# A change to a kernel

A Trainium2 kernel in Tile. Each change is traced through the code before it is run; then its result is given, and at the end why.

## The inputs

From the reference program:

~~~python
kernel_name = 'mk_gnn_resnorm_d2_gnn_r8_8beab9'
~~~

The reference program's inputs, by name, type and shape:

~~~text
x: float32 [6250, 128]
src: int32 [100000]
dst: int32 [100000]
edge_attr_16: float32 [100000, 16]
L0_gnn_W1: float32 [272, 128]
L0_gnn_b1: float32 [128]
L0_gnn_W2: float32 [128, 128]
L0_gnn_b2: float32 [128]
L0_gnn_W3: float32 [256, 128]
L0_gnn_b3: float32 [128]
L0_gnn_W4: float32 [128, 128]
L0_gnn_b4: float32 [128]
L1_gnn_eps: float32 []
L1_gnn_W1: float32 [128, 128]
L1_gnn_b1: float32 [128]
L1_gnn_W2: float32 [128, 128]
L1_gnn_b2: float32 [128]
L1_gnn_gamma: float32 [128]
L1_gnn_beta: float32 [128]
~~~

## The kernel

This version passes the check below. Parts that the changes do not touch are left out, as marked.

~~~python
from contextlib import ExitStack
import concourse.bass as bass
import concourse.tile as tile
from concourse import mybir
from concourse._compat import with_exitstack
F32 = mybir.dt.float32
F16 = mybir.dt.float16
BF16 = mybir.dt.bfloat16
I32 = mybir.dt.int32
AF = mybir.ActivationFunctionType
OP = mybir.AluOpType
AX = mybir.AxisListType
PSUM = bass.MemoryType.PSUM
DRAM = bass.MemoryType.DRAM
N = 6250
E = 100000
D = 128
DE = 16
NB = 49
NS = 196
EP = NS * 512
LO = 32
WS = 96
WT = 72
NQ = 32 * (NS - 1) + WS
RING = 1536
NC = 13
TB = 125
TC = 500
EPS = 1e-5
KW = 5
NW = 1250
NWB = 10
SL = 880
SN = 1776
FAR = 8192
TAIL = 80 * 1279 + SN - SL - E
NJ = 25
CJ = 250
HS = 1024.0
QS = 16.0
TOP = 65000.0
EC = 7168
NEC = EP // EC
def dram_ap(ap, offset, pattern):
    return bass.AP(tensor=ap.tensor, offset=ap.offset + offset, ap=pattern)
@with_exitstack
def gnn_kernel(ctx, tc, xT, x, srcT, dstT, dstF, sd, efT, ef, src, dst,
# ... lines 49 to 51 left out
    cst = ctx.enter_context(tc.tile_pool(name="cst", bufs=1))
    dr = ctx.enter_context(tc.tile_pool(name="dr", bufs=1, space=DRAM))
    zT = cst.tile([128, N], F32, name="zT")
    flag = cst.tile([1, 1], I32, name="flag")
    w23 = cst.tile([128, D], F32, name="w23")
    b23 = cst.tile([3, D], F32, name="b23")
    b1s = cst.tile([3, 4, D], BF16, name="b1s")
    b4s = cst.tile([3, 4, D], BF16, name="b4s")
    c2s = cst.tile([3, 4, D], BF16, name="c2s")
    bs = cst.tile([3, 1, D], BF16, name="bs")
    ones3 = cst.tile([3, 128], BF16, name="ones3")
    PD = dr.tile([N, D], F32, name="PD")
    X1D = dr.tile([N, D], F32, name="X1D")
    def bcast(ap, n, name, pool=cst, parts=128):
        t = pool.tile([parts, n], F32, name=name)
        nc.scalar.dma_start(t, dram_ap(ap, 0, [[0, parts], [1, n]]))
        return t
    def col(ap, name):
        t = cst.tile([128, 1], F32, name=name)
        nc.scalar.dma_start(t, dram_ap(ap, 0, [[1, 128], [1, 1]]))
        return t
    def weight(ap, name, pool=cst):
        t = pool.tile([128, D], F32, name=name)
        nc.scalar.dma_start(t, ap)
        return t
    pi = cst.tile([128, 1], I32, name="pi")
    nc.gpsimd.iota(pi, pattern=[[0, 1]], base=0, channel_multiplier=1)
    ji = cst.tile([128, 128], I32, name="ji")
    nc.gpsimd.iota(ji, pattern=[[1, 128]], base=0, channel_multiplier=0)
    jf = cst.tile([128, 128], F32, name="jf")
    pf = cst.tile([128, 1], F32, name="pf")
    ident = cst.tile([128, 128], F32, name="ident")
    onesf = cst.tile([128, 1], F32, name="onesf")
    epsc = cst.tile([128, 1], F32, name="epsc")
    w1ab = cst.tile([128, 2, D], F32, name="w1ab")
    w3s = cst.tile([128, 2, D], F32, name="w3s")
    epc = cst.tile([128, 1], F32, name="epc")
    ope = cst.tile([128, 1], F32, name="ope")
    shared = {}
    w4s = cst.tile([128, D], F32, name="w4s")
    v1s = cst.tile([128, D], F32, name="v1s")
    v2s = cst.tile([128, D], F32, name="v2s")
    gab = cst.tile([128, D], F32, name="gab")
    beb = cst.tile([128, D], F32, name="beb")
    def split3(tmp, sel, vs, os):
        n = len(vs)
        parts = [tmp.tile([3, D], BF16, name=f"part{n}{i}") for i in range(n)]
        accs = [tmp.tile([3, D], F32, name=f"acc{n}{i}") for i in range(n)]
# ... lines 100 to 112 left out
    def moments(pool, r, nb, m):
        st = pool.tile([128, 4, 6], F32, name="st_")
        mv = pool.tile([128, 4, 2], F32, name="mv")
        for j in range(nb):
            nc.vector.bn_stats(st[:m, j, :], r[:m, j, :])
        for j in range(nb):
            nc.vector.bn_aggr(mv[:m, j, :], st[:m, j, :])
        return mv
    def shift(mv, rs, nb, m):
        nc.vector.scalar_tensor_tensor(mv[:m, :nb, 0], mv[:m, :nb, 0], -1.0, rs[:m, :nb],
                                       op0=OP.mult, op1=OP.mult)
    def normal(dst_t, r, mv, rs, nb, m):
        for j in range(nb):
            nc.scalar.activation(dst_t[:m, j, :], r[:m, j, :], AF.Identity, bias=mv[:m, j, 0:1],
                                 scale=rs[:m, j:j + 1])
    def mlp0(c, wk, ps, sums, degree, h1=None):
        n0 = 512 * c
        n = min(512, N - n0)
        nb, m = (n + 127) // 128, min(128, n)
        xt = wk.tile([128, 512], F32, name="xt_")
        nc.sync.dma_start(xt[:, :n], xT[:, n0:n0 + n])
        xr = wk.tile([128, 4, D], F32, name="xr")
# ... lines 135 to 140 left out
        pu = ps.tile([128, 512], F32, name="mp")
        nc.tensor.matmul(pu[:, :n], w3s[:, 0, :], xt[:, :n], start=True, stop=False)
        nc.tensor.matmul(pu[:, :n], w23, sums(n0, n), start=False, stop=False)
        nc.tensor.matmul(pu[:, :n], bl, dg, start=False, stop=True)
        yield
        yield
        u = wk.tile([128, 512], F32, name="u")
        nc.scalar.activation(u[:, :n], pu[:, :n], AF.Silu, bias=shared["cols"][0])
        yield
        po = ps.tile([128, 4, D], F32, name="mp")
        nc.tensor.matmul(po[:m, :nb, :].rearrange("p a b -> p (a b)"), ones3[:, :m],
                         b4s[:, :nb, :].rearrange("p a b -> p (a b)"), start=True, stop=False)
        for j in range(nb):
            nc.tensor.matmul(po[:m, j, :], u[:, 128 * j:128 * j + m], w4s, start=False, stop=(j == nb - 1))
        yield
        yield
# ... lines 157 to 162 left out
        v = wk.tile([128, 4], F32, name="v_")
        y = wk.tile([128, 4], F32, name="y_")
        q = wk.tile([128, 4], F32, name="q_")
# ... lines 166 to 184 left out
        x1 = wk.tile([128, 4, D], F32, name="u")
        normal(x1, r, mv, y, nb, m)
        nc.scalar.dma_start(X1D[n0:n0 + n, :].rearrange("(a p) f -> p a f", p=m), x1[:m, :nb, :])
        yield
        if h1 is not None:
            b = 4 * c
            nc.scalar.activation(h1[:m, 0, b:b + nb, :], x1[:m, :nb, :], AF.Copy, scale=HS)
        yield
        pt = ps.tile([128, 512], F32, name="mp")
        for j in range(nb):
            nc.tensor.transpose(pt[:, 128 * j:128 * j + m], x1[:m, j, :], ident[:m, :m])
        yield
        if h1 is not None:
            nc.vector.scalar_tensor_tensor(h1[:m, 1, b:b + nb, :], x1[:m, :nb, :], HS,
                                           h1[:m, 0, b:b + nb, :], op0=OP.mult, op1=OP.subtract)
        yield
        zc = zT[:, n0:n0 + n]
        nc.vector.scalar_tensor_tensor(zc, pt[:, :n], ope, zc, op0=OP.mult, op1=OP.add)
    def mlp1(c, wk, ps):
        n0 = TC * c
        n = min(TC, N - n0)
        nb = n // TB
        def view(ap):
            return ap[n0:n0 + n, :].rearrange("(a p) f -> p a f", p=TB)
        xs = wk.tile([TB, 4, D], F32, name="xs")
        nc.sync.dma_start(xs[:, :nb, :], view(X1D))
        yield
        pu = ps.tile([128, 512], F32, name="mu")
        nc.tensor.matmul(pu[:, :n], v1s, zT[:, n0:n0 + n], start=True, stop=True)
        u = wk.tile([128, 512], F32, name="w")
        nc.scalar.activation(u[:, :n], pu[:, :n], AF.Relu, bias=shared["cols"][1])
        yield
        po = ps.tile([TB, 4, D], F32, name="mo")
        nc.tensor.matmul(po[:, :nb, :].rearrange("p a b -> p (a b)"), ones3[:, :TB],
                         c2s[:, :nb, :].rearrange("p a b -> p (a b)"), start=True, stop=False)
        for j in range(nb):
            nc.tensor.matmul(po[:, j, :], u[:, TB * j:TB * (j + 1)], v2s, start=False, stop=(j == nb - 1))
        r = wk.tile([TB, 4, D], F32, name="r")
        nc.vector.tensor_add(r[:, :nb, :], po[:, :nb, :], xs[:, :nb, :])
        mv = moments(wk, r, nb, TB)
        rs = wk.tile([128, 4], F32, name="rs")
# ... lines 226 to 228 left out
        g = wk.tile([TB, 4, D], F32, name="g")
# ... lines 230 to 234 left out
        nc.gpsimd.tensor_tensor(gv, gv, beb[:TB, None, :].to_broadcast([TB, nb, D]), op=OP.add)
        nc.vector.scalar_tensor_tensor(gv, gv, 0.0, xs[:, :nb, :], op0=OP.max, op1=OP.add)
        mv = moments(wk, g, nb, TB)
        rs = wk.tile([128, 4], F32, name="rs")
# ... lines 239 to 241 left out
        y = wk.tile([TB, 4, D], F32, name="y")
# ... lines 243 to 245 left out
    def windows():
        AD = dr.tile([NJ, 128, NB * CJ], F16, name="AD")
        QD = dr.tile([NQ, 2, D], F16, name="QD")
        ED = dr.tile([NEC, 2 * DE, EC], F16, name="ED")
        WD = dr.tile([2 * DE, 2, D], F16, name="WD")
        RD = dr.tile([EP], F16, name="RD")
        lab = cst.tile([128, NWB * 128], F16, name="lab")
        low = cst.tile([128, NWB * 128], F16, name="low")
        nod = cst.tile([128, NWB * 128], F16, name="nod")
        relw = cst.tile([128, NS * 4], F32, name="relw")
        srcs = cst.tile([128, EP // 128], I32, name="srcs")
        ok = cst.tile([128, 32], F32, name="ok")
        with tc.tile_pool(name="tmp", bufs=1) as tmp, tc.tile_pool(name="pro", bufs=3) as pro, \
                tc.tile_pool(name="prop", bufs=3, space=PSUM) as prop:
            nc.sync.dma_start(w1ab, dram_ap(W1, 0, [[D, 128], [128 * D, 2], [1, D]]))
            dshift = []
            for k in (0, 1, 128):
                t = tmp.tile([98, 1024], I32, name=f"dst{k}")
                nc.scalar.dma_start(t, dram_ap(dstF, SL + k, [[1024, 98], [1, 1024]]))
                dshift.append(t)
            dstr, dstn, dstm = dshift
            xts = []
            for k in range(NC):
                n0, n1 = 512 * k, min(512 * (k + 1), N)
                xt = pro.tile([128, 512], F32, name="xt", bufs=NC)
                nc.sync.dma_start(xt[:, :n1 - n0], xT[:, n0:n1])
                xts.append(xt)
            rows3 = [bcast(v, D, f"row{k}", tmp, 3) for k, v in enumerate((b1, b4, c2))]
            wc = tmp.tile([2 * DE, D], F32, name="wc")
            for k in range(2):
                nc.scalar.dma_start(wc[DE * k:DE * (k + 1)], W1[256:272, :])
            nc.scalar.dma_start(srcs, srcT)
            dsts = tmp.tile([128, EP // 128], I32, name="dsts")
            nc.scalar.dma_start(dsts, dstT)
            sbase = tmp.tile([98, 2, 512], I32, name="sbase")
            nc.gpsimd.iota(sbase, pattern=[[32, 2], [0, 512]], base=-LO, channel_multiplier=64)
            tbase = tmp.tile([98, 8, 128], I32, name="tbase")
            nc.gpsimd.iota(tbase, pattern=[[8, 8], [0, 128]], base=-LO, channel_multiplier=64)
            wbase = tmp.tile([128, NS * 4], I32, name="wbase")
# ... lines 285 to 291 left out
            zq = tmp.tile([128, 2, D], F16, name="zq")
            nc.vector.memset(zq, 0.0)
            nc.vector.tensor_scalar(ident, jf, pf, None, op0=OP.is_equal)
            relh = tmp.tile([98, 1024], F16, name="relh")
            nc.vector.tensor_tensor(relh, dstr, sbase.rearrange("p a b -> p (a b)"), op=OP.subtract)
            nc.sync.dma_start(dram_ap(RD, 0, [[1024, 98], [1, 1024]]), relh)
            sel = cst.tile([3, 3], F32, name="sel")
# ... lines 299 to 302 left out
            ws = tmp.tile([2 * DE, 2, D], F16, name="ws")
# ... lines 304 to 306 left out
            for k in range(NC):
                n0, n = 512 * k, min(512, N - 512 * k)
                nb, m = (n + 127) // 128, min(128, n)
                pp = prop.tile([128, 4, D], F32, name="pp")
                for j in range(nb):
                    nc.tensor.matmul(pp[:m, j, :], xts[k][:, 128 * j:128 * j + m], w1ab[:, 0, :],
                                     start=True, stop=True)
                pt = pro.tile([128, 4, D], F32, name="pt")
                if k % 2:
                    nc.vector.tensor_copy(pt[:m, :nb, :], pp[:m, :nb, :])
                else:
                    nc.scalar.activation(pt[:m, :nb, :], pp[:m, :nb, :], AF.Copy)
                nc.sync.dma_start(PD[n0:n0 + n, :].rearrange("(a p) f -> p a f", p=m), pt[:m, :nb, :])
# ... lines 320 to 323 left out
            relt = tmp.tile([98, 1024], F32, name="relt")
            nc.vector.tensor_tensor(relt, dstr, tbase.rearrange("p a b -> p (a b)"), op=OP.subtract)
            inlo = tmp.tile([98, 1024], F32, name="inlo")
            nc.vector.tensor_scalar(inlo, relt, 0.0, None, op0=OP.is_ge)
            inside = tmp.tile([98, 1024], F16, name="inside")
# ... lines 329 to 335 left out
        def pool(name, bufs, stack=main, **k):
            return stack.enter_context(tc.tile_pool(name=name, bufs=bufs, **k))
        fx, wk, ld, ed, ac = pool("fx", 1), pool("wk", 1), pool("ld", 3), pool("ed", 2), pool("ac", 4)
        pmp = pool("pmp", 1, space=PSUM)
        eps_ = pool("eps", 1, psum, space=PSUM)
        h1 = fx.tile([128, 2, NB, D], F16, name="h1")
        sT = fx.tile([128, RING], F32, name="sT")
        qws = [fx.tile([128, 2, 2 * D], F16, name=f"qw{k}") for k in range(3)]
        ohb = [fx.tile([128, 4, WS], F32, name=f"oh{k}") for k in range(2)]
        jh = fx.tile([128, 128, 2], F16, name="jh")
        lh = fx.tile([128, NB * KW, 2], F16, name="lh")
        j5 = fx.tile([128, KW], F16, name="j5")
        oneh = fx.tile([128, 3], F16, name="oneh")
        b3c, c1c, b2c = shared["cols"] = col(b3, "b3c"), col(c1, "c1c"), col(b2, "b2c")
        running = []
        def tick():
            while running:
                try:
                    next(running[0])
                    return
                except StopIteration:
                    running.pop(0)
        def qpart(c):
            n0 = 512 * c
            n = min(512, N - n0)
            nb, m = (n + 127) // 128, min(128, n)
            xq = wk.tile([128, 512], F32, name="xt_")
            nc.sync.dma_start(xq[:, :n], xT[:, n0:n0 + n])
            yield
            yield
            pq = pmp.tile([128, 4, D], F32, name="mp")
            nc.tensor.matmul(pq[:m, :nb, :].rearrange("p a b -> p (a b)"), ones3[:, :m],
                             b1s[:, :nb, :].rearrange("p a b -> p (a b)"), start=True, stop=False)
            for j in range(nb):
                nc.tensor.matmul(pq[:m, j, :], xq[:, 128 * j:128 * j + m], w1ab[:, 1, :], start=False,
                                 stop=(j == nb - 1))
            yield
            yield
            qh = wk.tile([128, 4, 2, D], F16, name="xr")
            nc.scalar.activation(qh[:m, :nb, 0, :], pq[:m, :nb, :], AF.Copy, scale=QS)
            yield
            sq = wk.tile([128, 4, D], F16, name="u")
# ... lines 378 to 384 left out
        def epart(p):
            ew = wk.tile([128, EC // 8], F32, name="xt_")
# ... lines 387 to 389 left out
            eh = wk.tile([128, EC // 8], F16, name="xr")
            nc.scalar.activation(eh, ew, AF.Copy)
            yield
            el = wk.tile([128, EC // 8], F16, name="u")
# ... lines 394 to 399 left out
        def weights():
            nc.sync.dma_start(epc, dram_ap(eps, 0, [[0, 128], [1, 1]]))
            nc.sync.dma_start(w3s, dram_ap(W3, 0, [[D, 128], [128 * D, 2], [1, D]]))
            w2s = wk.tile([128, D], F32, name="u")
# ... lines 404 to 411 left out
            pw = pmp.tile([128, 4, D], F32, name="mp")
            nc.tensor.transpose(pw[:, 0, :], w2s, ident)
            yield
            w2T = wk.tile([128, D], F32, name="xr")
            nc.vector.tensor_copy(w2T, pw[:, 0, :])
            yield
            pw = pmp.tile([128, 4, D], F32, name="mp")
            nc.tensor.matmul(pw[:, 0, :], w2T, w3s[:, 1, :], start=True, stop=True)
            nc.tensor.matmul(pw[:3, 1, :], b2c.to_broadcast([128, 3]), w3s[:, 1, :], start=True, stop=True)
            yield
            nc.vector.tensor_copy(w23, pw[:, 0, :])
            nc.vector.tensor_copy(b23, pw[:3, 1, :])
            yield
            b23r = wk.tile([3, D], F32, name="b23r")
# ... lines 426 to 428 left out
        def degree(n0, n):
            w0 = n0 // KW
            w1 = min(-(-(n0 + n) // KW), NW)
            nw = w1 - w0
            on = ed.tile([128, 104, KW], F16, name="dg", bufs=1)
# ... lines 434 to 436 left out
            pd = pmp.tile([3, 512], F32, name="mp")
            o = n0 - KW * w0
            nc.tensor.matmul(pd[:, :n], oneh, on.rearrange("p a b -> p (a b)")[:, o:o + n],
                             start=True, stop=True)
            yield
            dg = ed.tile([3, 512], BF16, name="dg", bufs=1)
            nc.scalar.activation(dg[:, :n], pd[:, :n], AF.Copy)
            yield bs[:, 0, :], dg[:, :n]
        LD = 2
        held, gts, ohs, pss = {}, {}, {}, {}
        def tiles_of(s):
            return 4 if s < NS - 1 else 2
        def load(q):
            if q * LD >= NS:
                return
            w = 512 * LD
            rb = ld.tile([WS, LD, 512], F16, name="rb")
            nc.sync.dma_start(rb.rearrange("p a b -> p (a b)"), dram_ap(RD, w * q, [[0, WS], [1, w]]))
            st = ld.tile([128, LD, 512], F16, name="st")
            p, o = divmod(w * q, EC)
            nc.sync.dma_start(st[WS:].rearrange("p a b -> p (a b)"), ED[p, :, o:o + w])
            qw = qws[q % 3]
            nc.sync.dma_start(qw[:WS], dram_ap(QD, 32 * LD * q * 2 * D, [[2 * D, WS], [64 * D, LD], [1, 2 * D]]))
            held[q] = qw, st, rb
        def place(s):
            if s >= NS:
                return
            q, k = divmod(s, LD)
            if k == 0:
                load(q + 2)
            qw, st, rb = held[q]
            n = 128 * tiles_of(s)
            nc.vector.tensor_scalar(st[:WS, k, :n], rb[:, k, :n], pf[:WS], None, op0=OP.is_equal)
        def gather(s):
            if s >= NS:
                return
            q, k = divmod(s, LD)
            qw, st, rb = held[q]
            nt = tiles_of(s)
            pm = eps_.tile([128, 4, D], F32, name="pm")
            for t in range(nt):
                for h in range(2):
                    nc.tensor.matmul(pm[:, t, :], st[:, k, 128 * t:128 * t + 128], qw[:, k, D * h:D * (h + 1)],
                                     start=(h == 0), stop=(h == 1))
            gt = ed.tile([128, 4, D], F32, name="gt", bufs=8)
# ... lines 482 to 487 left out
        def message(s):
            if s >= NS:
                return
            nt = tiles_of(s)
            oh = ohb[s % 2]
            nc.vector.tensor_tensor(oh[:, :nt, :WT], jf[:, None, :WT].to_broadcast([128, nt, WT]),
                                    relw[:, 4 * s:4 * s + nt, None].to_broadcast([128, nt, WT]),
                                    op=OP.is_equal)
            ohs[s] = oh
            nc.scalar.activation(gts[s][:, :nt, :], gts[s][:, :nt, :], AF.Silu)
        def gain_edges(s):
            if s < 0 or s >= NS:
                return
            nt = tiles_of(s)
            gt, oh = gts.pop(s), ohs.pop(s)
            ps = eps_.tile([128, WS], F32, name="ps", bufs=2)
            for t in range(nt):
                w = WS if t == 0 else WT
                nc.tensor.matmul(ps[:, 8 * t:8 * t + w], gt[:, t, :], oh[:, t, :w], start=(t == 0),
                                 stop=(t == nt - 1))
            pss[s] = ps
        def keep_edges(s):
            if s < 0 or s >= NS:
                return
            ps, nt = pss.pop(s), tiles_of(s)
            a, b = max(32 * s - LO, 0), min(32 * s - LO + 8 * (nt - 1) + WT, NC * 512)
            while a < b:
                e = min(b, (a // RING + 1) * RING)
                w = slice(a % RING, a % RING + e - a)
                o = a - 32 * s + LO
                nc.vector.tensor_add(sT[:, w], sT[:, w], ps[:, o:o + e - a])
                a = e
        AHEAD = 6
        def prepare():
# ... lines 522 to 524 left out
            nc.vector.memset(zT, 0.0)
            nc.vector.memset(h1[:, :, NB - 1, :], 0.0)
            nc.vector.tensor_copy(jh, ji[:, :, None].to_broadcast([128, 128, 2]))
            li = wk.tile([128, NB, KW], I32, name="u")
            nc.gpsimd.iota(li, pattern=[[1, NB], [NB, KW]], base=0, channel_multiplier=0)
            nc.vector.tensor_copy(
                lh, li.rearrange("p a b -> p (a b)")[:, :, None].to_broadcast([128, NB * KW, 2]))
            nc.vector.tensor_copy(j5, ji[:, :KW])
            nc.vector.memset(oneh, 1.0)
# ... lines 534 to 549 left out
        def step(s, between=()):
            nonlocal nextq, nexte
            if nexte < NEC and s >= 14 * nexte - 28:
                running.append(epart(nexte))
                nexte += 1
            if nextq < NC and s >= 16 * nextq - 30:
                running.append(qpart(nextq))
                nextq += 1
            gather(s + AHEAD)
            message(s)
            tick()
            place(s + AHEAD + 1)
            tick()
            gain_edges(s - 1)
            for f in between:
                f()
            tick()
            keep_edges(s - 1)
            tick()
        with tc.tile_pool(name="tmp2", bufs=1) as tmp:
            firsti = tmp.tile([128, NWB], I32, name="firsti")
            nc.gpsimd.iota(firsti, pattern=[[128 * KW, NWB]], base=0, channel_multiplier=KW)
            basei = tmp.tile([128, NWB], I32, name="basei")
            nc.gpsimd.iota(basei, pattern=[[128 * 80, NWB]], base=-SL, channel_multiplier=80)
            first = tmp.tile([128, NWB], F32, name="first")
            nc.vector.tensor_copy(first, firsti)
            cnt = tmp.tile([128, NWB], F32, name="cnt")
            base = tmp.tile([128, NWB], F32, name="base")
            nc.vector.tensor_copy(base, basei)
            starti = tmp.tile([128, NWB], I32, name="starti")
            kb = tmp.tile([128, NWB, 128, 2], I32, name="kb")
            def search(b):
                dw = tmp.tile([128, SN], I32, name="dw", bufs=2)
                nc.sync.dma_start(dw, dram_ap(dstF, 128 * 80 * b, [[80, 128], [1, SN]]))
                lt = tmp.tile([128, SN], F16, name="kn")
                nc.vector.tensor_scalar(lt, dw, first[:, b:b + 1], 0.0, op0=OP.is_lt, op1=OP.add,
                                        accum_out=cnt[:, b:b + 1])
            def fetch(b):
                nc.vector.tensor_scalar(starti[:, b:b + 1], cnt[:, b:b + 1], base[:, b:b + 1], float(E),
                                        op0=OP.add, op1=OP.min)
                nc.gpsimd.indirect_dma_start(
                    out=kb[:, b].rearrange("p a b -> p (a b)"), out_offset=None, in_=sd,
                    in_offset=bass.IndirectOffsetOnAxis(ap=starti[:, b:b + 1], axis=0))
            kk = {}
            def keys(b):
                if not kk:
                    kk["n"] = tmp.tile([128, NWB, 128], F32, name="kn")
                    kk["l"] = tmp.tile([128, NWB, 128], F32, name="dw", bufs=2)
                    kk["h"] = tmp.tile([128, NWB, 128], I32, name="dw", bufs=2)
                kn, hi, kl = kk["n"], kk["h"], kk["l"]
                src_, dst_ = kb[:, b:b + 5, :, 0], kb[:, b:b + 5, :, 1]
                n5, h5, l5 = kn[:, b:b + 5], hi[:, b:b + 5], kl[:, b:b + 5]
                nc.vector.tensor_scalar(h5, src_, 7, None, op0=OP.logical_shift_right)
                nc.vector.scalar_tensor_tensor(l5, h5, -128.0, src_, op0=OP.mult, op1=OP.add)
                nc.vector.tensor_tensor(n5, dst_, first[:, b:b + 5, None].to_broadcast([128, 5, 128]),
                                        op=OP.subtract)
            def label(b):
                kn, hi = kk["n"], kk["h"]
                nc.vector.scalar_tensor_tensor(kn[:, b:b + 5], kn[:, b:b + 5], float(NB), hi[:, b:b + 5],
                                               op0=OP.mult, op1=OP.add)
            def turn(o, k):
                for b, nb in ((0, 4), (4, 4), (8, 2)):
                    pk = pmp.tile([128, 4, D], F32, name="mp")
                    for i in range(nb):
                        nc.tensor.transpose(pk[:, i, :], k[:, b + i, :], ident)
                    yield
                    yield
                    nc.vector.tensor_scalar(o[:, 128 * b:128 * (b + nb)],
                                            pk[:, :nb, :].rearrange("p a b -> p (a b)"), 2047.0, -1.0,
                                            op0=OP.min, op1=OP.max)
                    yield
            def finish_keys():
                yield from turn(low, kk["l"])
                yield from turn(nod, kk["n"])
                label(0)
                yield
                label(5)
                yield
                yield from turn(lab, kk["n"])
            running.append(weights())
            for b in range(NWB + 1):
                fs = []
                if b < NWB:
                    fs.append(lambda: search(b))
                if b > 0:
                    fs.append(lambda: fetch(b - 1))
                step(b, fs)
            S0 = NWB + 1
            step(S0, [lambda: keys(0), lambda: keys(5)])
            running.append(finish_keys())
            S0 += 1
            while running:
                step(S0)
                S0 += 1
        ap_ = pool("ap", 2, late)
        aps = pool("aps", 2, late, space=PSUM)
        A = {}
        def two(t, n):
            return t[:, None, :, :].to_broadcast([128, 5, n, 2])
        def key(t, w, n):
            v = t[:, w:w + 10].rearrange("p (g two) -> p g two", two=2)
            return v[:, :, None, :].to_broadcast([128, 5, n, 2])
        hot = {}
        def onehots(b):
            ol = ed.tile([128, 5, 128, 2], F16, name="ol")
            nc.vector.tensor_tensor(ol, two(jh, 128), key(low, 10 * b, 128), op=OP.is_equal)
            tick()
            ob = ed.tile([128, 5, NB * KW, 2], F16, name="ob")
            nc.vector.tensor_tensor(ob, two(lh, NB * KW), key(lab, 10 * b, NB * KW), op=OP.is_equal)
            hot[b] = ol, ob
        def count(b, i):
            j, bi = divmod(b, 5)
            if bi == 0 and i == 0:
                A[j] = ap_.tile([128, NB, CJ], F16, name="A")
            ol, ob = hot[b]
            pa = aps.tile([128, 2, 256], F32, name="pa")
            for k in range(2):
                nc.tensor.matmul(pa[:, k, :NB * KW], ol[:, i, :, k], ob[:, i, :, k], start=True, stop=True)
            o = 50 * bi + 10 * i
            nc.scalar.activation(
                A[j][:, :, o:o + 10].rearrange("p h (w k) -> p h w k", k=KW),
                pa[:, :, :NB * KW].rearrange("p w (h k) -> p h w k", k=KW), AF.Copy)
        gains = []
        def dense(pd, k, blocks, at, i0, i1):
            nb = len(blocks)
            for i in range(i0, min(i1, nb)):
                for h in range(2):
                    nc.tensor.matmul(pd[:, k, :], h1[:, h, blocks[i], :], at(blocks[i]),
                                     start=(i == 0 and h == 0), stop=(i == nb - 1 and h == 1))
        def gain(pd, j, nj):
            def f():
                z = zT[:, CJ * j:CJ * (j + nj)]
                nc.vector.scalar_tensor_tensor(z, pd[:, :nj, :].rearrange("p a b -> p (a b)"), 1.0 / HS, z,
                                               op0=OP.mult, op1=OP.add)
            gains.append(f)
        def drain(k=0):
            while len(gains) > k:
                gains.pop(0)()
        def row_items(j, nb):
            pd = []
            items = []
            for i in range(0, nb, 4):
                def f(i=i):
                    if i == 0:
                        drain(1)
                        pd.append(pmp.tile([128, 2, CJ], F32, name="pd", bufs=2))
                    dense(pd[0], 0, range(nb), lambda b: A[j][:, b, :], i, i + 4)
                    if i + 4 >= nb:
                        gain(pd[0], j, 1)
                items.append((j, f))
            return items
        def col_items(blocks, ready):
            items = []
            n = len(blocks) * CJ
            for j in range(0, ready, 2):
                nj = min(2, ready - j)
                at = []
                def g(j=j, nj=nj, at=at):
                    at.append(ac.tile([128, 2, 4, CJ], F16, name="at"))
                    nc.sync.dma_start(
                        at[0].rearrange("p a b c -> p a (b c)")[:, :nj, :n],
                        AD[j:j + nj, :, blocks[0] * CJ:blocks[0] * CJ + n].rearrange("a p b -> p a b"))
                def f(j=j, nj=nj, at=at):
                    drain(1)
                    pd = pmp.tile([128, 2, CJ], F32, name="pd", bufs=2)
                    for k in range(nj):
                        dense(pd, k, blocks, lambda b: at[0][:, k, b - blocks[0], :], 0, 4)
                    gain(pd, j, nj)
                items.append((g, f))
            return items
        rowq, colq, loaded, units, storeq = [], [], [], [], []
        done = dict(c=0, built=0)
        def dense_work(k):
            while k > 0 and (rowq or colq or loaded):
                while colq and len(loaded) < 4:
                    g, f = colq.pop(0)
                    g()
                    loaded.append(f)
                if rowq:
                    rowq.pop(0)[1]()
                    k -= 1
                elif loaded:
                    loaded.pop(0)()
                    k -= 2
        def stored(j):
            nb = min(4 * done["c"], NB)
            for b in range(nb, NB, 8):
                def f(b=b):
                    w = slice(b * CJ, min(b + 8, NB) * CJ)
                    nc.sync.dma_start(AD[j][:, w], A[j].rearrange("p a b -> p (a b)")[:, w])
                storeq.append(f)
            rowq.extend(row_items(j, nb))
            done["built"] = j + 1
        def store(n):
            while storeq and n > 0:
                storeq.pop(0)()
                n -= 1
        def finish(c):
            store(len(storeq))
            done["c"] = c + 1
            colq.extend(col_items(range(4 * c, min(4 * c + 4, NB)), done["built"]))
        def chunk(c):
            def sums(n0, n):
                return sT[:, n0 % RING:n0 % RING + n]
            def run():
                yield from mlp0(c, wk, pmp, sums, degree, h1)
                nc.vector.memset(sums(512 * c, 512), 0.0)
                finish(c)
            running.append(run())
        PACE, RATE = 0.85, 1.6
        nbatch, c, credit = 0, 0, 0.0
        for s in range(S0, NS + 1):
            if c < NC - 1 and 32 * (s - 1) - LO >= 512 * (c + 1):
                chunk(c)
                c += 1
            work = [drain, lambda: store(1)]
            k = min(len(units), 5)
            if nbatch < 125 and nbatch < PACE * (s - S0 + 1):
                work.append(lambda b=nbatch: onehots(b))
                units.extend((nbatch, i) for i in range(5))
                nbatch += 1
            credit = min(credit + RATE, 3.0)
            nd = max(int(credit), -(-len(rowq) // 5))
            credit -= nd
            for x_ in range(max(k, nd)):
                def f(x_=x_):
                    if x_ < k:
                        b, i = units.pop(0)
                        if b % 5 == 0 and i == 0:
                            store(len(storeq))
                            dense_work(sum(r[0] <= b // 5 - 2 for r in rowq))
                        count(b, i)
                        if b % 5 == 4 and i == 4:
                            stored(b // 5)
                    if x_ < nd:
                        dense_work(1)
                work.append(f)
            step(s, work)
        late.close()
        psum.close()
        chunk(NC - 1)
        while running:
            tick()
        dense_work(1000)
        drain()
        good = wk.tile([128, 32], F32, name="good")
        nc.vector.tensor_scalar(good, ok, TOP * TOP, None, op0=OP.is_le)
        tot = wk.tile([128, 4], F32, name="tot")
        nc.vector.tensor_copy(tot[:, :3], ok[:, :3])
        nc.vector.reduce_sum(tot[:, 3:4], good, axis=AX.X)
        p1 = pmp.tile([128, 512], F32, name="mp")
        nc.tensor.matmul(p1[:1, :4], onesf, tot, start=True, stop=True)
        for k, v in enumerate((E, EP, E, 128 * 32)):
            nc.vector.tensor_scalar(tot[:1, k:k + 1], p1[:1, k:k + 1], float(v), None, op0=OP.is_equal)
        nc.vector.tensor_mul(tot[:1, 0:2], tot[:1, 0:2], tot[:1, 2:4])
        nc.vector.tensor_mul(flag, tot[:1, 0:1], tot[:1, 1:2])
        main.close()
    def last():
        with tc.tile_pool(name="tk", bufs=3) as wk, tc.tile_pool(name="tp", bufs=2, space=PSUM) as ps:
            run = []
            for c in range(NC):
                run.append(mlp1(c, wk, ps))
                for g in list(run):
                    if next(g, run) is run:
                        run.remove(g)
            while run:
                for g in list(run):
                    if next(g, run) is run:
                        run.remove(g)
    TE = 125
    def general():
        AD = dr.tile([N + 128, 132], F32, name="AD")
        with tc.tile_pool(name="gn", bufs=1) as gn, tc.tile_pool(name="gps", bufs=1, space=PSUM) as gps:
            low = gn.tile([128, 128], F32, name="low")
            nc.vector.tensor_scalar(low, jf, pf, None, op0=OP.is_lt)
            dump = gn.tile([128, 1], F32, name="dump")
            nc.vector.tensor_scalar(dump, pf, float(N), None, op0=OP.add)
            w1c = gn.tile([DE, D], F32, name="w1c")
            nc.sync.dma_start(w1c, W1[256:272, :])
            zr = gn.tile([125, 51, 132], F32, name="zr")
            def scatter(layer):
                nc.vector.memset(zr, 0.0)
                nc.sync.dma_start(AD[0:N, :].rearrange("(p a) f -> p a f", p=125), zr[:, :50, :])
                nc.sync.dma_start(AD[N:N + 125, :], zr[:, 0, :])
                nc.sync.dma_start(AD[N + 125:N + 128, :], zr[:3, 0, :])
                with tc.For_i(0, E, TE) as e:
                    si = gn.tile([TE, 1], I32, name="si")
                    nc.sync.dma_start(si, src[bass.ds(e, TE)])
                    di = gn.tile([TE, 1], I32, name="di")
                    nc.sync.dma_start(di, dst[bass.ds(e, TE)])
                    dib = gn.tile([TE, TE], I32, name="dib")
                    nc.sync.dma_start(dib, dst[bass.ds(e, TE)].rearrange("e o -> o e").to_broadcast([TE, TE]))
                    df = gn.tile([TE, 1], F32, name="df")
                    nc.vector.tensor_copy(df, di)
                    same = gn.tile([TE, TE], F32, name="same")
                    nc.vector.tensor_scalar(same, dib, df, None, op0=OP.is_equal)
                    sl = gn.tile([TE, TE], F32, name="sl")
                    before = gn.tile([TE, 1], F32, name="before")
                    nc.vector.scalar_tensor_tensor(sl, same, 1.0, low[:TE, :TE], op0=OP.mult, op1=OP.mult,
                                                   accum_out=before)
                    first = gn.tile([TE, 1], F32, name="first")
                    nc.vector.tensor_scalar(first, before, 0.0, None, op0=OP.is_equal)
                    to = gn.tile([TE, 1], F32, name="to")
                    nc.vector.tensor_sub(to, df, dump[:TE])
                    toi = gn.tile([TE, 1], I32, name="toi")
                    nc.vector.scalar_tensor_tensor(toi, to, first, dump[:TE], op0=OP.mult, op1=OP.add)
                    m = gn.tile([TE, 132], F32, name="m")
                    nc.vector.memset(m, 1.0)
                    g = gn.tile([TE, D], F32, name="g_")
                    nc.gpsimd.indirect_dma_start(
                        out=g, out_offset=None, in_=PD if layer == 0 else X1D,
                        in_offset=bass.IndirectOffsetOnAxis(ap=si, axis=0))
                    if layer == 0:
                        g2 = gn.tile([TE, D], F32, name="g2")
# ... lines 864 to 866 left out
                        et = gn.tile([DE, TE], F32, name="et")
                        nc.sync.dma_start(et, ef[bass.ds(e, TE), :].rearrange("e f -> f e"))
                        pr = gps.tile([TE, D], F32, name="pr")
                        nc.tensor.matmul(pr, et, w1c, start=True, stop=True)
                        nc.vector.tensor_add(g, g, pr)
                        nc.vector.tensor_add(g, g, g2)
                        nc.scalar.activation(m[:, :D], g, AF.Silu)
                    else:
                        nc.vector.tensor_copy(m[:, :D], g)
                    pc = gps.tile([TE, 132], F32, name="pc")
                    nc.tensor.matmul(pc, same, m, start=True, stop=True)
                    old = gn.tile([TE, 132], F32, name="old")
                    nc.gpsimd.indirect_dma_start(
                        out=old, out_offset=None, in_=AD,
                        in_offset=bass.IndirectOffsetOnAxis(ap=toi, axis=0))
                    nc.vector.tensor_add(old, old, pc)
                    nc.gpsimd.indirect_dma_start(
                        out=AD, out_offset=bass.IndirectOffsetOnAxis(ap=toi, axis=0),
                        in_=old, in_offset=None)
                for b in range(NB):
                    n0 = 128 * b
                    m_ = min(128, N - n0)
                    ar = gn.tile([128, 132], F32, name="ar")
                    nc.sync.dma_start(ar[:m_], AD[n0:n0 + m_, :])
                    pt = gps.tile([128, 128], F32, name="ptr")
                    nc.tensor.transpose(pt[:, :m_], ar[:m_, :D], ident[:m_, :m_])
                    if layer == 0:
                        nc.vector.tensor_copy(sT[:, n0:n0 + m_], pt[:, :m_])
                    else:
                        nc.vector.tensor_add(zT[:, n0:n0 + m_], zT[:, n0:n0 + m_], pt[:, :m_])
                    if layer == 0:
                        pg = gps.tile([1, 128], F32, name="pg")
                        nc.tensor.transpose(pg[:, :m_], ar[:m_, D:D + 1], ident[:m_, :m_])
                        nc.vector.tensor_copy(deg[:, n0:n0 + m_], pg[:, :m_])
            deg = gn.tile([1, N], F32, name="deg")
            sT = gn.tile([128, N], F32, name="sT")
            QG = dr.tile([N, D], F32, name="QG")
            b1b = bcast(b1, D, "b1b", gn)
            for b in range(NB):
                n0 = 128 * b
                m_ = min(128, N - n0)
                xb = gn.tile([128, 128], F32, name="xb")
                nc.sync.dma_start(xb[:, :m_], xT[:, n0:n0 + m_])
                pq = gps.tile([128, D], F32, name="pc")
                nc.tensor.matmul(pq[:m_], xb[:, :m_], w1ab[:, 1, :], start=True, stop=True)
                qb = gn.tile([128, D], F32, name="qb")
                nc.vector.tensor_add(qb[:m_], pq[:m_], b1b[:m_])
# ... lines 914 to 916 left out
            for c in range(NC):
                for _ in mlp0(c, gn, gps, lambda n0, n: sT[:, n0:n0 + n],
                              lambda n0, n: [(b23[:1], deg[:, n0:n0 + n])]):
                    pass
            scatter(1)
        last()
    with tc.manual_schedule():
        windows()
        last()
    rv = nc.values_load(flag[0:1, 0:1], min_val=0, max_val=1)
    with tc.If(rv == 0):
        general()
def build(nc, shapes):
    args = [nc.dram_tensor(n, s, d, kind="ExternalInput").ap() for n, s, d in shapes]
    args.append(nc.dram_tensor("out_0_dram", (N, D), F32, kind="ExternalOutput").ap())
    with tile.TileContext(nc) as tc:
        gnn_kernel(tc, *args)
def lay_out(i):
# ... lines 935 to 937 left out
    def padded(a, n, v):
        return np.concatenate([a, np.full(n, v, a.dtype)])
    pad = EP - E
    efT = np.concatenate([ef.T, np.zeros((DE, pad), ef.dtype)], axis=1)
# ... lines 942 to 948 left out
    for n in ("W1", "b1", "W2", "b2", "W3", "b3", "W4", "b4"):
        a.append((n, c(i["L0_gnn_" + n])))
    a.append(("eps", np.asarray(i["L1_gnn_eps"]).reshape(1)))
    for n in ("W1", "b1", "W2", "b2", "gamma", "beta"):
        a.append(("L1_" + n, c(i["L1_gnn_" + n])))
    return a
def kernel(**inputs):
    import concourse.bacc as bacc
    from concourse.bass_utils import run_bass_kernel_spmd
    arrays = lay_out(inputs)
    nc = bacc.Bacc("TRN2", target_bir_lowering=False, num_devices=1)
    build(nc, [(n, a.shape, mybir.dt.from_np(a.dtype)) for n, a in arrays])
    r = run_bass_kernel_spmd(nc, [dict(arrays)], core_ids=[0])
    return r.results[0]["out_0_dram"]
~~~

## The check

Each version is built for the chip and then run in the instruction-level simulator with its race detector on. The run must end, and the outputs must be finite and agree with the reference within bounds. A version can fail by a data race, a semaphore race, a deadlock, NaN or inf, wrong values, a read of memory that it has not written, or a refusal by the build. The simulator fills memory that was never written with NaN and refuses most reads of bytes that still belong to an earlier tile. Tile gives a tile its slot at its first write; tiles of one tag take their slots in the order in which the code first writes them, while other ready work may be reordered; a deadlock over slots is found when the kernel is built.

## Change 1, to the kernel above

~~~diff
--- before.py
+++ after.py
@@ -670,12 +670,6 @@
                 A[j][:, :, o:o + 10].rearrange("p h (w k) -> p h w k", k=KW),
                 pa[:, :, :NB * KW].rearrange("p w (h k) -> p h w k", k=KW), AF.Copy)
         gains = []
-        def dense(pd, k, blocks, at, i0, i1):
-            nb = len(blocks)
-            for i in range(i0, min(i1, nb)):
-                for h in range(2):
-                    nc.tensor.matmul(pd[:, k, :], h1[:, h, blocks[i], :], at(blocks[i]),
-                                     start=(i == 0 and h == 0), stop=(i == nb - 1 and h == 1))
         def gain(pd, j, nj):
             def f():
                 z = zT[:, CJ * j:CJ * (j + nj)]
@@ -685,69 +679,75 @@
         def drain(k=0):
             while len(gains) > k:
                 gains.pop(0)()
-        def row_items(j, nb):
-            pd = []
-            items = []
-            for i in range(0, nb, 4):
-                def f(i=i):
-                    if i == 0:
-                        drain(1)
-                        pd.append(pmp.tile([128, 2, CJ], F32, name="pd", bufs=2))
-                    dense(pd[0], 0, range(nb), lambda b: A[j][:, b, :], i, i + 4)
-                    if i + 4 >= nb:
-                        gain(pd[0], j, 1)
-                items.append((j, f))
-            return items
-        def col_items(blocks, ready):
-            items = []
+        def pair(pd, k, b, at, first, last):
+            for h in range(2):
+                nc.tensor.matmul(pd[:, k, :], h1[:, h, b, :], at, start=(first and h == 0), stop=(last and h == 1))
+        def row(j, nb):
+            drain(1)
+            pd = pmp.tile([128, 2, CJ], F32, name="pd", bufs=2)
+            for b in range(nb):
+                pair(pd, 0, b, A[j][:, b, :], b == 0, b == nb - 1)
+                if b == nb - 1:
+                    gain(pd, j, 1)
+                yield
+        def column(j, nj, blocks):
+            store(j + nj - 1)
             n = len(blocks) * CJ
-            for j in range(0, ready, 2):
-                nj = min(2, ready - j)
-                at = []
-                def g(j=j, nj=nj, at=at):
-                    at.append(ac.tile([128, 2, 4, CJ], F16, name="at"))
-                    nc.sync.dma_start(
-                        at[0].rearrange("p a b c -> p a (b c)")[:, :nj, :n],
-                        AD[j:j + nj, :, blocks[0] * CJ:blocks[0] * CJ + n].rearrange("a p b -> p a b"))
-                def f(j=j, nj=nj, at=at):
-                    drain(1)
-                    pd = pmp.tile([128, 2, CJ], F32, name="pd", bufs=2)
-                    for k in range(nj):
-                        dense(pd, k, blocks, lambda b: at[0][:, k, b - blocks[0], :], 0, 4)
-                    gain(pd, j, nj)
-                items.append((g, f))
-            return items
+            at = ac.tile([128, 2, 4, CJ], F16, name="at")
+            nc.sync.dma_start(at.rearrange("p a b c -> p a (b c)")[:, :nj, :n],
+                              AD[j:j + nj, :, blocks[0] * CJ:blocks[0] * CJ + n].rearrange("a p b -> p a b"))
+            yield
+            drain(1)
+            pd = pmp.tile([128, 2, CJ], F32, name="pd", bufs=2)
+            for k in range(nj):
+                for i, b in enumerate(blocks):
+                    pair(pd, k, b, at[:, k, i, :], i == 0, b == blocks[-1])
+                    if k == nj - 1 and b == blocks[-1]:
+                        gain(pd, j, nj)
+                    yield
         rowq, colq, loaded, units, storeq = [], [], [], [], []
         done = dict(c=0, built=0)
-        def dense_work(k):
-            while k > 0 and (rowq or colq or loaded):
+        now = [None, None]
+        def dense(k):
+            while k > 0:
                 while colq and len(loaded) < 4:
-                    g, f = colq.pop(0)
-                    g()
-                    loaded.append(f)
-                if rowq:
-                    rowq.pop(0)[1]()
+                    g = colq.pop(0)
+                    next(g)
+                    loaded.append(g)
+                if now[1] is None:
+                    if rowq:
+                        now[:] = rowq.pop(0)
+                    elif loaded:
+                        now[:] = NJ, loaded.pop(0)
+                    else:
+                        return
+                if next(now[1], now) is now:
+                    now[1] = None
+                else:
                     k -= 1
-                elif loaded:
-                    loaded.pop(0)()
-                    k -= 2
         def stored(j):
             nb = min(4 * done["c"], NB)
-            for b in range(nb, NB, 8):
+            for b in range(nb, NB, PIECE):
                 def f(b=b):
-                    w = slice(b * CJ, min(b + 8, NB) * CJ)
+                    w = slice(b * CJ, min(b + PIECE, NB) * CJ)
                     nc.sync.dma_start(AD[j][:, w], A[j].rearrange("p a b -> p (a b)")[:, w])
-                storeq.append(f)
-            rowq.extend(row_items(j, nb))
+                storeq.append((j, f))
+            if nb:
+                rowq.append((j, row(j, nb)))
             done["built"] = j + 1
-        def store(n):
-            while storeq and n > 0:
-                storeq.pop(0)()
+        def store(j, n=1000):
+            while storeq and n > 0 and storeq[0][0] <= j:
+                storeq.pop(0)[1]()
                 n -= 1
+        def release(j):
+            store(j)
+            while (rowq and rowq[0][0] <= j) or (now[1] is not None and now[0] <= j):
+                dense(1)
         def finish(c):
-            store(len(storeq))
             done["c"] = c + 1
-            colq.extend(col_items(range(4 * c, min(4 * c + 4, NB)), done["built"]))
+            blocks = range(4 * c, min(4 * c + 4, NB))
+            for j in range(0, done["built"], 2):
+                colq.append(column(j, min(2, done["built"] - j), blocks))
         def chunk(c):
             def sums(n0, n):
                 return sT[:, n0 % RING:n0 % RING + n]
@@ -756,33 +756,33 @@
                 nc.vector.memset(sums(512 * c, 512), 0.0)
                 finish(c)
             running.append(run())
-        PACE, RATE = 0.85, 1.6
+        def unit():
+            b, i = units.pop(0)
+            if b % 5 == 0 and i == 0:
+                release(b // 5 - 2)
+            count(b, i)
+            if b % 5 == 4 and i == 4:
+                stored(b // 5)
+        PIECE, PACE, RATE, MOST = 8, 0.85, 8, 12
         nbatch, c, credit = 0, 0, 0.0
         for s in range(S0, NS + 1):
             if c < NC - 1 and 32 * (s - 1) - LO >= 512 * (c + 1):
                 chunk(c)
                 c += 1
-            work = [drain, lambda: store(1)]
+            work = [drain, lambda: store(NJ, 1)]
             k = min(len(units), 5)
             if nbatch < 125 and nbatch < PACE * (s - S0 + 1):
                 work.append(lambda b=nbatch: onehots(b))
                 units.extend((nbatch, i) for i in range(5))
                 nbatch += 1
-            credit = min(credit + RATE, 3.0)
-            nd = max(int(credit), -(-len(rowq) // 5))
+            credit = min(credit + RATE - (k if k else 0) * 0.0, MOST)
+            nd = int(credit)
             credit -= nd
-            for x_ in range(max(k, nd)):
-                def f(x_=x_):
-                    if x_ < k:
-                        b, i = units.pop(0)
-                        if b % 5 == 0 and i == 0:
-                            store(len(storeq))
-                            dense_work(sum(r[0] <= b // 5 - 2 for r in rowq))
-                        count(b, i)
-                        if b % 5 == 4 and i == 4:
-                            stored(b // 5)
-                    if x_ < nd:
-                        dense_work(1)
+            for i in range(5):
+                def f(i=i):
+                    if i < k:
+                        unit()
+                    dense(nd * (i + 1) // 5 - nd * i // 5)
                 work.append(f)
             step(s, work)
         late.close()
@@ -790,7 +790,7 @@
         chunk(NC - 1)
         while running:
             tick()
-        dense_work(1000)
+        dense(10000)
         drain()
         good = wk.tile([128, 32], F32, name="good")
         nc.vector.tensor_scalar(good, ok, TOP * TOP, None, op0=OP.is_le)
~~~

### Trace

1. The hunks, in order.
- Hunk 1: `dense(pd,k,blocks,at,i0,i1)` is removed.
- Hunk 2: `pair`, `row` and `column` replace `row_items` and `col_items`. They touch PSUM tag `pd` (bufs 2), tag `at` (pool `ac`, 4 slots), `A` (pool `ap`, 2 slots), `h1` and DRAM `AD`. `dense(k)` keeps one current generator in `now`. `storeq` entries carry j. `store(j, n)` and `release(j)` are new. `finish` loses its `store(len(storeq))`.
- Hunk 3: `unit()` is new, with PIECE=8, RATE=8, MOST=12, and five work items per step.
- Hunk 4: the final call becomes `dense(10000)`.

2. Rate. `credit = min(0+8-0, 12) = 8`, nd=8, and credit returns to 0 on every step. The shares `nd*(i+1)//5 - nd*i//5` are 1, 2, 1, 2, 2, summing to 8 pairs. The old RATE was 1.6 items; for row items of 4 blocks that is 6.4 pairs. `k` and `nd` are read by closure inside `step(s, work)`, in the iteration that set them. `PIECE` is bound before `stored` first runs.

3. Coverage of (j, block) pairs. `stored(j)` takes nb = min(4·done["c"], 49) blocks from SBUF by `row`. Blocks nb..48 go to `AD[j]`. Each later `finish(c)` queues `column` for j < built over blocks 4c..4c+3. With done["c"]=3: the row covers blocks 0..11, the stores cover 12..19, …, 44..48, and finish(3) reads 12..15. With nb=0 no row is queued and every block comes through columns. For c=12, `range(48,49)` gives n=250. Each pair is counted once.

4. Is `AD` written before `column` reads it? `column` begins with `store(j + nj - 1)`. `storeq` is filled in rising j, because `stored` runs in rising j. The loop `storeq[0][0] <= j` therefore emits every pending piece of j..j+nj−1 before the `dma_start` that reads `AD[j:j+nj]`. For the pair j, j+1, both were stored with nb ≤ 4c, since both precede finish(c). The columns read lie in nb·250..12250, which were written. The writes are traced first, so Tile holds the read behind them.

5. Accumulation flags. `row`: start at b=0,h=0 and stop at b=nb−1,h=1, on `pd[:,0,:]`. `column`: `pd` is 2×250×4 = 2000 bytes, one bank. k=0 runs all its blocks before k=1 sets start. The Trainium skill, PSUM — Partial Sum Buffer, says a first matmul clears the written-bits of the bank and leaves the data. Group k=0 is complete by then, and no later matmul adds to it. `now` holds a single generator until exhaustion, so a row and a column never interleave. `at[:, k, i, :]` matches the flat layout (b c), with n = len(blocks)·250. With nj=1 only k=0 is written, and `gain` reads `pd[:, :nj, :]`.

6. Generator bookkeeping. `next(now[1], now) is now` is true only on exhaustion; a bare `yield` gives None. `gain` is called before the last yield, so it is queued when the last pair is emitted. `now[:] = NJ, loaded.pop(0)` marks a column with 25, which is above any j in `release`.

7. Slots of `pd`. `drain(1)` precedes each allocation. At the allocation of pd_n, pd_{n−1} is finished with its gain queued or emitted, and after `drain(1)` the gain of pd_{n−2} is emitted. The second slot is released by an instruction traced earlier, so two slots suffice.

8. Slots of `A`. `release(b//5-2)` runs before `count` allocates A[j]. It emits the stores of j−2 and drives `dense(1)` until the row of j−2 is exhausted. If a column is current, it is finished first, then `rowq` has priority. For j=0 and j=1 the argument is negative and nothing matches. All readers of A[j−2] precede the first write of A[j].

9. `late.close()`. The last batch 124 is issued at s−S0+1 > 145.9; with S0 a few tens its units end before s=196. `stored(24)` then queues at most 7 stores and one row of at most 49 pairs, about 7 steps. The value of S0 depends on the left-out yields of `weights`, `qpart` and `epart`, so the exact margin is not computed.

10. Slots of `at`. Does the count of live tiles stay within 4? Old code: `loaded.pop(0)()` emitted all matmuls of the item at once, so at a new `g()` the three waiting tiles plus the new one made 4. New code: the fill loop `while colq and len(loaded) < 4` sits at the head of every trip of `while k > 0`. Run by hand after a finish with built ≥ 9, giving five or more columns c0..c4:
- trip 1: loads c0..c3 (4 tiles), `now` = c0, loaded = 3; emits pair (k=0, i=0) of c0, 2 of its 16 matmuls.
- trip 2: len(loaded)=3 < 4, so `next(c4)` allocates a fifth `at` and traces its DMA. c0 still has 7 pairs unemitted.
Five tiles of tag `at` are live against `pool("ac", 4)`. The case occurs: built reaches 9 near s = S0+53, and chunks 4 to 12 finish later, e.g. finish(8) near s≈150 with built≈20 queues 10 columns.

11. Does the fifth load merely wait, or does it close a cycle? The DMA of c4 needs the slot of c0, which is freed by matmuls traced after it. The whole of `windows()` is under `tc.manual_schedule()`. The name, and the hand-paced `tick` and `credit` code, indicate that trace order is kept.
- If slots are given while walking trace order, c4's first write finds no free slot and its release lies later: a deadlock over slots at build.
- If only per-queue order is kept, the sync queue blocks at c4's DMA until c0's remaining pairs run on TensorE. The Trainium skill, PSUM page, states that matmuls start and complete in program order. A cycle exists when a TensorE instruction ahead of c0's last pair needs a sync DMA behind c4's. At 8 pairs per step, c0's 8 pairs usually straddle a step. Between lie `gather`, `count` and `tick()` work. `mlp0` and `qpart` do `nc.sync.dma_start(xt…)` and then matmuls on `xt` a few ticks later. `gather` uses `load(q+2)` issued 5 or 6 steps earlier.
- A row has priority only when `now[1]` is None, but a worse case follows from it: c4 is loaded while c0 is current; then c0 ends and a row runs; c5 loads only after c1 is popped. So each blocked load waits for at most 7 pairs, about one step. In that window a `release` or a chunk's `xt_` load followed by `matmul(pu, w3s, xt)` can fall before c0's tail. With some 90 columns, each with a blocked load, and chunks running for 28 ticks, such an overlap is plausible but not proved.

12. Weighing. Coverage, flags, `AD` order, `pd` slots and `A` slots close on printed lines. The new fault is five live `at` tiles on four slots, with the fifth write traced before the release it needs. This is fixed by the trace and happens for every finish with five or more columns. Under a kept order it is expected to show as a slot deadlock when the kernel is built. A pass remains possible if the scheduler defers the fifth load without blocking. The forecast is a deadlock.

Verdict before the run: it deadlocks (chance of passing: 25 in 100).

### Result

The version deadlocked.

~~~text
DeadlockException: Deadlock detected!
Tile pa_10162 (needed by I-10163, InstMatmult from kernel.py::667) is waiting for a slot of tag 'pa' (without tag= or offset=, a tile's tag is its name) of pool 'aps' (bufs=2); all of that tag's slots are held by pa_10148, pa_10154.
Tile at_10095 (needed by I-10096, InstDMACopy from kernel.py::697) is waiting for a slot of tag 'at' (without tag= or offset=, a tile's tag is its name) of pool 'ac' (bufs=4); all of that tag's slots are held by at_10014, at_9849, at_9851, at_9853.
If the tiles on a line above must be live at the same time, raise bufs= for their tag or give some of them another tag.
  line 960, in kernel: build(nc, [(n, a.shape, mybir.dt.from_np(a.dtype)) for n, a in arrays])
  line 932, in build: with tile.TileContext(nc) as tc:
~~~

## Trying a fix

Steps 10 and 11 found this fault: at_10095, from the line-697 DMA in `column`, waits on the four `at` slots of `ac`, while pa_10162 waits in the same deadlock. `len(loaded) < 4` omits the column in `now`; the limit must leave it a slot.

~~~diff
--- before.py
+++ after.py
@@ -711,5 +711,5 @@
         def dense(k):
             while k > 0:
-                while colq and len(loaded) < 4:
+                while colq and len(loaded) < 3:
                     g = colq.pop(0)
                     next(g)
~~~

At most three columns wait in `loaded` and one is in `now`, so four `at` tiles are live, and every new load follows the last matmul of the column whose slot it takes. Slots of `pd`, `A` and `pa` are then also released by earlier traced instructions. The remaining risk is a fault hidden so far, such as a row or store of the last `A` left over at `late.close()`; the step count makes that unlikely. Chance of passing: 88 in 100.

The patched version passed the check.

The run confirms that lowering the limit to 3 removes the deadlock; the patched version was not run on a chip. The patch cures the fault for the check. It gives up one early load: while a row is in `now`, only three columns wait and one `at` slot stays unused. Raising the 4 of `pool("ac", 4)` to 5 is another possible mend, at 4000 more bytes per partition; it was not tried. The forecast's "the step count makes that unlikely" rests on left-out yields.

## Why change 1 failed

A slot is given at a tile's first write, so a write traced while the tag's slots are all held, ahead of the last use that would free one, can close a cycle in the build. The limit has to cover the column being worked on as well as those waiting. Before the change `loaded.pop(0)()` traced all of an item's matmuls at once, so no column was left half done when the next load was traced.

On a chip. The build stops while the instructions are being ordered, so no program exists and nothing reaches a chip.

The trace in hindsight. Step 10 decided it, and the patched version, which changes only the limit, bears it out.

Step 11's "each blocked load waits for at most 7 pairs" holds as a count in trace order. Its "each with a blocked load" is false: columns loaded while fewer than four `at` tiles are live, such as the first four, find a free slot.

Step 11's "some 90 columns" and step 10's "built≈20" were estimates resting on S0, whose yields are left out, as was step 9. Step 11 guessed at `tc.manual_schedule()`. Its candidate cycle, through the `xt` load, does not appear in the message; the message names `pa`, whose slots the trace never counted, and does not name what keeps them held. The result settles step 12's doubt: a fifth load is not always deferred harmlessly.

To carry over. When a prefetch queue's consumer changes from running an item whole to running it piecewise through a generator, recount the live tiles of the tag, including the item popped but unfinished, against the tag's `bufs`.
